# A change to a kernel

A Trainium2 kernel in raw Bass. Each change is traced through the code before it is run; then its result is given, and at the end why.

## The inputs

The reference program's inputs, by name, type and shape:

~~~text
x: float32 [64, 128, 128]
adj: float32 [64, 128, 128]
nodemask: bool [64, 128]
L0_gnn_W: float32 [128, 128]
L0_gnn_b: float32 [128]
L1_gnn_W1: float32 [256, 128]
L1_gnn_b1: float32 [128]
L1_gnn_W2: float32 [128, 128]
L1_gnn_b2: float32 [128]
L1_gnn_gamma: float32 [128]
L1_gnn_beta: float32 [128]
L2_gnn_theta: float32 [128, 128]
L2_gnn_bias: float32 [128]
L3_gnn_W1: float32 [128, 128]
L3_gnn_b1: float32 [128]
L3_gnn_W2: float32 [128, 128]
L3_gnn_b2: float32 [128]
L3_gnn_eps: float32 [1]
~~~

## The kernel

This version passes the check below.

~~~python
from contextlib import ExitStack
import concourse.bass as bass
from concourse import mybir
F32 = mybir.dt.float32
BF16 = mybir.dt.bfloat16
F16 = mybir.dt.float16
U8 = mybir.dt.uint8
ALU = mybir.AluOpType
ACT = mybir.ActivationFunctionType
AX = mybir.AxisListType
P = 128
GRAPHS = 64
EPS = 1e-5
NB = 4
CW = NB * P
SLOTS = 2
ROUNDS = GRAPHS // (NB * SLOTS)
CHUNKS = GRAPHS // NB
UG = 8
GW = UG * P
GROUPS = GRAPHS * P // UG
RING = 4
ITERS = GROUPS // RING
GPG = P // UG
QUAD = 4
QUADS = P // QUAD
PARTS = 3
DVE_UNITS = 1
ACT_UNITS = UG - DVE_UNITS
AHEAD = 3
SZ = 64.0
SW = 64.0
def gnn_stack(nc, x, adj, nodemask, w0, b0, w1, b1, w2, b2, gamma, beta, theta, bias2,
              w31, b31, w32, b32, eps3, out):
    a_scratch = nc.dram_tensor("a_scratch", [GRAPHS, PARTS, P, P], BF16, kind="Internal").ap()
    with ExitStack() as ctx:
        def sb(name, shape, dt=F32):
            return ctx.enter_context(nc.sbuf_tensor(name, shape, dt))
        def sem(name):
            return ctx.enter_context(nc.semaphore(name))
        X = sb("X", [P, GRAPHS * P])
        ADJT = sb("ADJT", [P, GRAPHS * P])
        NAT = sb("NAT", [P, GRAPHS * P])
        BT = sb("BT", [P, GRAPHS * P])
        S = sb("S", [P, GRAPHS])
        DINV = sb("DINV", [P, GRAPHS])
        DSQ = sb("DSQ", [P, GRAPHS])
        MASK = sb("MASK", [P, GRAPHS])
        W0 = sb("W0", [P, P]); W1A = sb("W1A", [P, P]); W1B = sb("W1B", [P, P]); W2 = sb("W2", [P, P])
        W2C = sb("W2C", [P, P])
        NW2C = sb("NW2C", [P, P])
        TH = sb("TH", [P, P]); W31 = sb("W31", [P, P]); W32 = sb("W32", [P, P])
        B0R = sb("B0R", [P, P]); B2R = sb("B2R", [P, P]); BETAR = sb("BETAR", [P, P])
        BIAS2R = sb("BIAS2R", [P, P]); B32R = sb("B32R", [P, P])
        B2C = sb("B2C", [P, P])
        B1 = sb("B1", [P, 1]); NB1 = sb("NB1", [P, 1]); B31 = sb("B31", [P, 1])
        GAM = sb("GAM", [P, 1]); E3 = sb("E3", [P, 1]); E3P1 = sb("E3P1", [P, 1]); EPSC = sb("EPSC", [P, 1])
        MEANS = sb("MEANS", [P, 4])
        IDENT = sb("IDENT", [P, P])
        GAMS = sb("GAMS", [P, 1])
        DIAGE = sb("DIAGE", [P, P])
        NHALF = sb("NHALF", [P, UG])
        MRAW = sb("MRAW", [GRAPHS, P], U8); MROW = sb("MROW", [GRAPHS, P])
        SEL = sb("SEL", [P, QUADS, P], BF16)
        def slots(name, shape, dt=F32):
            return [sb(f"{name}{c}", shape, dt) for c in range(SLOTS)]
        ADJ = slots("ADJ", [P, NB, P])
        H = slots("H", [P, NB, P])
        TT = slots("TT", [P, NB, P])
        T1 = slots("T1", [P, NB, P])
        AF = slots("AF", [P, NB, P])
        APART = slots("APART", [P, NB, PARTS, P], BF16)
        ST = slots("ST", [P, NB, 6]); MV = slots("MV", [P, NB, 2])
        SD = slots("SD", [P, NB]); RS = slots("RS", [P, NB]); NM = slots("NM", [P, NB])
        RSD = slots("RSD", [P, NB]); NMD = slots("NMD", [P, NB])
        HID = sb("HID", [P, RING, UG, P])
        AROWS = sb("AROWS", [P, 2, QUAD * P], BF16)
        ZH = sb("ZH", [P, RING, UG, P], F16)
        ZL = sb("ZL", [P, RING, UG, P], F16)
        JUNK = [t[:].rearrange("p b l -> p (b l)").bitcast(BF16).rearrange("p (u l) -> p u l", l=P) for t in AF]
        STZ = sb("STZ", [P, RING, DVE_UNITS, 6])
        VAR = sb("VAR", [P, RING, UG, 2])
        VE = sb("VE", [P, RING, UG]); RSTD = sb("RSTD", [P, RING, UG]); W32F = sb("W32F", [P, RING, UG])
        W16 = sb("W16", [P, RING, UG, 2], F16)
        PS = ctx.enter_context(nc.psum_tensor("PS", [P, 8, 512], F32))
        def bank(c, k):
            return PS[:, 4 * c + k, :].rearrange("p (b l) -> p b l", b=NB)
        def chunk(t, n):
            return t[:, bass.ds(n * CW, CW)].rearrange("p (b l) -> p b l", b=NB)
        def graph_at(base):
            if isinstance(base, int):
                return base * RING // GPG
            return nc.s_assert_within(base >> 2, 0, GRAPHS - 1,
                                      skip_runtime_bounds_check_because="base is below ITERS")
        def rows4(t):
            return t[:, :].rearrange("p (o l) -> p o l", o=1).broadcast_to([P, NB, P])
        def cols4(t, n):
            return t[:, bass.ds(n * NB, NB)].rearrange("p (b o) -> p b o", o=1).broadcast_to([P, NB, P])
        weights_in = sem("weights_in"); passed = sem("passed")
        const_step = sem("const_step"); pool_const = sem("pool_const"); ident_ready = sem("ident_ready")
        setup_step = sem("setup_step"); setup_done = sem("setup_done")
        mask_turned = sem("mask_turned")
        loaded = [sem(f"loaded{c}") for c in range(SLOTS)]
        reloaded = [sem(f"reloaded{c}") for c in range(SLOTS)]
        a_stored = [sem(f"a_stored{c}") for c in range(SLOTS)]
        out_stored = [sem(f"out_stored{c}") for c in range(SLOTS)]
        class Norm:
            def __init__(self, n):
                self.stats, self.var, self.std, self.rstd, self.scale, self.scaled, self.h = (
                    sem(f"ln{n}_{s}") for s in ("stats", "var", "std", "rstd", "scale", "scaled", "h"))
        ln = [Norm(n) for n in range(4)]
        adj_turned = sem("adj_turned"); adjt_kept = sem("adjt_kept"); rowsum = sem("rowsum")
        l0_agg = sem("l0_agg"); l0_agg_copied = sem("l0_agg_copied"); l0_out = sem("l0_out")
        l0_biased = sem("l0_biased"); x1_ready = sem("x1_ready")
        h_turned = sem("h_turned"); h_turned_copied = sem("h_turned_copied")
        ab_ready = sem("ab_ready"); na_kept = sem("na_kept"); b_kept = sem("b_kept")
        a_prod = sem("a_prod"); a_full = sem("a_full"); a_part0 = sem("a_part0")
        a_rest = sem("a_rest"); a_part1 = sem("a_part1"); a_part2 = sem("a_part2")
        rows_in = sem("rows_in"); hid_ready = sem("hid_ready"); z_ready = sem("z_ready")
        zl_ready = sem("zl_ready")
        act_used = sem("act_used")
        bn_done = sem("bn_done"); var_ready = sem("var_ready")
        weight_step = sem("weight_step"); weight_ready = sem("weight_ready")
        ring_free = sem("ring_free"); u_free = sem("u_free")
        deg_ready = sem("deg_ready"); deg_root = sem("deg_root"); dinv_ready = sem("dinv_ready")
        beta_prod = sem("beta_prod"); beta_added = sem("beta_added"); u_scaled = sem("u_scaled"); u_turned = sem("u_turned")
        x2_ready = sem("x2_ready"); bias_added = sem("bias_added")
        l2_agg = sem("l2_agg"); l2_agg_copied = sem("l2_agg_copied"); l2_out = sem("l2_out")
        l2_normed = sem("l2_normed"); x3_ready = sem("x3_ready")
        l3_agg = sem("l3_agg"); l3_agg_copied = sem("l3_agg_copied"); l3_mid = sem("l3_mid")
        l3_relu = sem("l3_relu"); l3_out = sem("l3_out"); l3_biased = sem("l3_biased")
        l3_masked = sem("l3_masked"); x4_ready = sem("x4_ready")
        WEIGHT_LOADS = 17
        def wait_apart(eng, semaphore, count):
            eng.wait_ge(semaphore, count)
            eng.sem_inc(passed, 1)
        block = ctx.enter_context(nc.Block())
        @block.sync
        def _(sp):
            def column(v):
                return v.rearrange("(p o) -> p o", o=1)
            def everywhere(v):
                return v.rearrange("(o l) -> o l", o=1).broadcast_to([P, P])
            def load(n, c):
                sp.dma_start(chunk(X, n), x[bass.ds(n * NB, NB)].rearrange("b n f -> n b f")).then_inc(loaded[c], 16)
                sp.dma_start(ADJ[c][:], adj[bass.ds(n * NB, NB)].rearrange("b n f -> n b f")).then_inc(loaded[c], 16)
            def store_a(n, c):
                sp.wait_ge(a_part2, n + 1)
                sp.dma_start(a_scratch[bass.ds(n * NB, NB)].rearrange("b t i l -> i (b t) l"),
                             APART[c][:].rearrange("p b t l -> p (b t) l")).then_inc(a_stored[c], 16)
            for c in range(SLOTS):
                load(c, c)
                sp.sem_inc(a_stored[c], 16)
            for dst, src in ((W0, w0), (W1A, w1[0:P]), (W1B, w1[P:2 * P]), (W2, w2), (TH, theta),
                             (W31, w31), (W32, w32), (B0R, everywhere(b0)), (B2R, everywhere(b2)),
                             (BETAR, everywhere(beta)), (BIAS2R, everywhere(bias2)), (B32R, everywhere(b32)),
                             (B1, column(b1)), (B31, column(b31)), (GAM, column(gamma)),
                             (E3, eps3.rearrange("(o l) -> o l", o=1).broadcast_to([P, 1])), (MRAW, nodemask)):
                sp.dma_start(dst[:], src).then_inc(weights_in, 16)
            with sp.Fori(1, ROUNDS) as r:
                for c in range(SLOTS):
                    sp.wait_ge(adj_turned, r * SLOTS + (c + 1 - SLOTS))
                    sp.wait_ge(rowsum, r * SLOTS + (c + 1 - SLOTS))
                    load(r * SLOTS + c, c)
                for c in range(SLOTS):
                    store_a((r - 1) * SLOTS + c, c)
            for c in range(SLOTS):
                store_a((ROUNDS - 1) * SLOTS + c, c)
            for c in range(SLOTS):
                sp.wait_ge(a_stored[c], 16 * (ROUNDS + 1))
            def load_rows(b, slot):
                sp.dma_start(AROWS[0:PARTS * QUADS, slot, :],
                             a_scratch[b].rearrange("t (q s) l -> (t q) (s l)", s=QUAD)).then_inc(rows_in, 16)
            load_rows(0, 0)
            sp.wait_ge(rows_in, 16)
            load_rows(1, 1)
            with sp.Fori(1, GRAPHS // 2) as t:
                for k in range(2):
                    sp.wait_ge(rows_in, t * 32 + 16 * k)
                    sp.wait_ge(z_ready, t * (4 * GPG) + 2 * GPG * (k - 1))
                    load_rows(t * 2 + k, k)
            def reload(n, c):
                sp.dma_start(ADJ[c][:], adj[bass.ds(n * NB, NB)].rearrange("b n f -> n b f")).then_inc(reloaded[c], 16)
            def store_out(n, c):
                sp.wait_ge(x4_ready, n + 1)
                sp.dma_start(out[bass.ds(n * NB, NB)].rearrange("b n f -> n b f"), chunk(X, n)).then_inc(out_stored[c], 16)
            for c in range(SLOTS):
                reload(c, c)
            with sp.Fori(1, ROUNDS) as r:
                for c in range(SLOTS):
                    sp.wait_ge(l3_agg, r * SLOTS + (c + 1 - SLOTS))
                    reload(r * SLOTS + c, c)
                for c in range(SLOTS):
                    store_out((r - 1) * SLOTS + c, c)
            for c in range(SLOTS):
                store_out((ROUNDS - 1) * SLOTS + c, c)
            for c in range(SLOTS):
                sp.wait_ge(out_stored[c], 16 * ROUNDS)
        @block.gpsimd
        def _(pool):
            nc.gpsimd.memset(IDENT[:], 0.0).then_inc(const_step, 1)
            nc.gpsimd.memset(SEL[:], 0.0).then_inc(const_step, 1)
            nc.gpsimd.memset(AROWS[:], 0.0).then_inc(pool_const, 1)
            nc.gpsimd.memset(NHALF[:], -0.5).then_inc(pool_const, 1)
            nc.gpsimd.memset(EPSC[:], EPS).then_inc(pool_const, 1)
            pool.wait_ge(const_step, 2)
            nc.gpsimd.affine_select(out=IDENT[:], in_=IDENT[:], compare_op=ALU.not_equal, fill=1.0, base=0,
                                    pattern=[[-1, P]], channel_multiplier=1).then_inc(ident_ready, 1)
            for t in range(PARTS):
                pool.wait_ge(const_step, 2 + t)
                nc.gpsimd.affine_select(out=SEL[:], in_=SEL[:], compare_op=ALU.not_equal, fill=1.0, base=-QUADS * t,
                                        pattern=[[-1, QUADS], [0, P]], channel_multiplier=1).then_inc(const_step, 1)
            pool.wait_ge(adjt_kept, CHUNKS)
            pool.wait_ge(pool_const, 3)
            with pool.Fori(0, ITERS) as it:
                for s in range(RING):
                    g1 = it * RING + (s + 1)
                    pool.wait_ge(act_used, it * (2 * RING) + 2 * (s + 1))
                    wait_apart(pool, var_ready, g1)
                    nc.gpsimd.tensor_scalar(VE[:, s], VAR[:, s, :, 1], 1.0 / (SZ * SZ * SW * SW), EPS / (SW * SW),
                                            ALU.mult, ALU.add).then_inc(weight_step, 1)
                    pool.wait_ge(weight_step, it * (3 * RING) + (3 * s + 1))
                    nc.gpsimd.tensor_tensor(RSTD[:, s], VE[:, s], NHALF[:], ALU.pow).then_inc(weight_step, 1)
                    pool.wait_ge(weight_step, it * (3 * RING) + (3 * s + 2))
                    turned = ADJT[:, bass.ds(it * (RING * UG) + s * UG, UG)]
                    nc.gpsimd.tensor_tensor(W32F[:, s], RSTD[:, s], turned, ALU.mult)
                    nc.gpsimd.tensor_tensor(W16[:, s, :, 0], RSTD[:, s], turned, ALU.mult).then_inc(weight_step, 1)
                    pool.wait_ge(weight_step, it * (3 * RING) + (3 * s + 3))
                    nc.gpsimd.tensor_tensor(W16[:, s, :, 1], W32F[:, s], W16[:, s, :, 0],
                                            ALU.subtract).then_inc(weight_ready, 1)
            with pool.Fori(0, ROUNDS) as r:
                for c in range(SLOTS):
                    n = r * SLOTS + c
                    if c == 0:
                        pool.wait_ge(rowsum, CHUNKS)
                    nc.gpsimd.tensor_tensor(T1[c][:], rows4(BETAR), cols4(S, n), ALU.mult).then_inc(beta_prod, 1)
                for c in range(SLOTS):
                    n = r * SLOTS + c
                    pool.wait_ge(beta_prod, n + 1)
                    nc.gpsimd.tensor_tensor(chunk(X, n), chunk(X, n), T1[c][:], ALU.add).then_inc(beta_added, 1)
                for c in range(SLOTS):
                    n = r * SLOTS + c
                    wait_apart(pool, ln[2].h, n + 1)
                    nc.gpsimd.tensor_tensor(chunk(X, n), chunk(X, n), rows4(BIAS2R), ALU.add).then_inc(bias_added, 1)
                pool.wait_ge(x4_ready, r * SLOTS + SLOTS)
        @block.scalar
        def _(act):
            def norm_std(L, c, n):
                act.wait_ge(L.var, n + 1)
                nc.scalar.activation(SD[c][:], MV[c][:, :, 1], ACT.Sqrt, bias=EPSC[:, 0:1]).then_inc(L.std, 1)
            def norm_relu(L, c, n, rs, nm, ready):
                wait_apart(act, ready, n + 1)
                for b in range(NB):
                    ins = nc.scalar.activation(H[c][:, b, :], X[:, bass.ds(n * CW + b * P, P)], ACT.Relu,
                                               bias=nm[c][:, b:b + 1], scale=rs[c][:, b:b + 1])
                ins.then_inc(L.h, 1)
            act.wait_ge(pool_const, 3)
            act.wait_ge(setup_done, 1)
            with act.Fori(0, ROUNDS) as r:
                for c in range(SLOTS):
                    n = r * SLOTS + c
                    act.wait_ge(adj_turned, n + 1)
                    nc.scalar.activation(chunk(ADJT, n), bank(c, 0), ACT.Copy).then_inc(adjt_kept, 1)
                for c in range(SLOTS):
                    norm_std(ln[0], c, r * SLOTS + c)
                for c in range(SLOTS):
                    norm_relu(ln[0], c, r * SLOTS + c, RS, NM, ln[0].scale)
                for c in range(SLOTS):
                    n = r * SLOTS + c
                    act.wait_ge(l0_agg, n + 1)
                    nc.scalar.activation(TT[c][:], bank(c, 1), ACT.Copy).then_inc(l0_agg_copied, 1)
                for c in range(SLOTS):
                    norm_std(ln[1], c, r * SLOTS + c)
                for c in range(SLOTS):
                    norm_relu(ln[1], c, r * SLOTS + c, RS, NM, ln[1].scale)
                for c in range(SLOTS):
                    n = r * SLOTS + c
                    act.wait_ge(h_turned, n + 1)
                    nc.scalar.activation(TT[c][:], bank(c, 3), ACT.Copy).then_inc(h_turned_copied, 1)
                for c in range(SLOTS):
                    n = r * SLOTS + c
                    act.wait_ge(ab_ready, n + 1)
                    nc.scalar.activation(H[c][:], bank(c, 0), ACT.Identity, bias=NB1[:, 0:1], scale=-1.0)
                    nc.scalar.activation(chunk(NAT, n), bank(c, 0), ACT.Identity, bias=NB1[:, 0:1],
                                         scale=-1.0).then_inc(na_kept, 1)
                for c in range(SLOTS):
                    n = r * SLOTS + c
                    act.wait_ge(a_full, n + 1)
                    act.wait_ge(a_stored[c], r * 16 + 16)
                    nc.scalar.activation(APART[c][:, :, 0, :], AF[c][:], ACT.Copy).then_inc(a_part0, 1)
                for c in range(SLOTS):
                    n = r * SLOTS + c
                    act.wait_ge(a_rest, n + 1)
                    nc.scalar.activation(APART[c][:, :, 1, :], T1[c][:], ACT.Copy).then_inc(a_part1, 1)
            with act.Fori(0, ITERS) as it:
                for s in range(RING):
                    zb = 2 * (s % 2)
                    act.wait_ge(z_ready, it * (2 * RING) + 2 * (s + 1))
                    act.wait_ge(ring_free, it * RING + (s + 1))
                    nc.scalar.activation(ZH[:, s].rearrange("p u l -> p (u l)"),
                                         PS[:, zb:zb + 2, :].rearrange("p a l -> p (a l)"), ACT.Copy)
                    for u in range(ACT_UNITS):
                        ins = nc.scalar.activation(JUNK[s % 2][:, u, :], PS[:, zb + u // QUAD, (u % QUAD) * P:(u % QUAD + 1) * P],
                                                   ACT.Square, scale=float(P) ** -0.5,
                                                   accum_out=VAR[:, s, u, 1:2])
                        if u in (QUAD - 1, ACT_UNITS - 1):
                            ins.then_inc(act_used, 1)
            act.wait_ge(deg_ready, 1)
            nc.scalar.activation(DSQ[:], DINV[:], ACT.Sqrt).then_inc(deg_root, 1)
            act.wait_ge(u_free, GROUPS // 2 + 2)
            with act.Fori(0, ROUNDS) as r:
                for c in range(SLOTS):
                    n = r * SLOTS + c
                    nc.scalar.activation(AF[c][:], chunk(NAT, n), ACT.Copy, scale=GAMS[:, 0:1]).then_inc(u_scaled, 1)
                for c in range(SLOTS):
                    norm_std(ln[2], c, r * SLOTS + c)
                for c in range(SLOTS):
                    norm_relu(ln[2], c, r * SLOTS + c, RSD, NMD, ln[2].scaled)
                for c in range(SLOTS):
                    n = r * SLOTS + c
                    act.wait_ge(l2_agg, n + 1)
                    nc.scalar.activation(TT[c][:], bank(c, 1), ACT.Copy).then_inc(l2_agg_copied, 1)
                for c in range(SLOTS):
                    norm_std(ln[3], c, r * SLOTS + c)
                for c in range(SLOTS):
                    norm_relu(ln[3], c, r * SLOTS + c, RS, NM, ln[3].scale)
                for c in range(SLOTS):
                    n = r * SLOTS + c
                    act.wait_ge(l3_agg, n + 1)
                    nc.scalar.activation(TT[c][:], bank(c, 3), ACT.Copy).then_inc(l3_agg_copied, 1)
                for c in range(SLOTS):
                    n = r * SLOTS + c
                    act.wait_ge(l3_mid, n + 1)
                    nc.scalar.activation(AF[c][:], bank(c, 0), ACT.Relu, bias=B31[:, 0:1]).then_inc(l3_relu, 1)
                act.wait_ge(l3_out, r * SLOTS + SLOTS)
        @block.vector
        def _(dve):
            def norm_stats(L, c, n):
                for b in range(NB):
                    ins = nc.vector.bn_stats(ST[c][:, b, :], X[:, bass.ds(n * CW + b * P, P)])
                ins.then_inc(L.stats, 1)
            def norm_var(L, c, n):
                wait_apart(dve, L.stats, n + 1)
                for b in range(NB):
                    ins = nc.vector.bn_aggr(MV[c][:, b, :], ST[c][:, b, :])
                ins.then_inc(L.var, 1)
            def norm_rstd(L, c, n):
                dve.wait_ge(L.std, n + 1)
                nc.vector.reciprocal(RS[c][:], SD[c][:]).then_inc(L.rstd, 1)
            def norm_shift(L, c, n):
                dve.wait_ge(L.rstd, n + 1)
                nc.vector.scalar_tensor_tensor(out=NM[c][:], in0=MV[c][:, :, 0], scalar=-1.0, in1=RS[c][:],
                                               op0=ALU.mult, op1=ALU.mult).then_inc(L.scale, 1)
            dve.wait_ge(weights_in, 16 * WEIGHT_LOADS)
            nc.vector.tensor_reduce(MEANS[:, 0:1], W2[:], AX.X, ALU.add)
            nc.vector.tensor_reduce(MEANS[:, 1:2], B2R[:], AX.X, ALU.add)
            nc.vector.tensor_scalar(NB1[:], B1[:], -1.0, None, ALU.mult)
            nc.vector.tensor_copy(MROW[:], MRAW[:])
            nc.vector.tensor_scalar(E3P1[:], E3[:], 1.0, None, ALU.add).then_inc(setup_step, 1)
            dve.wait_ge(setup_step, 1)
            nc.vector.tensor_scalar(MEANS[:, 2:4], MEANS[:, 0:2], 1.0 / P, None, ALU.mult).then_inc(setup_step, 1)
            dve.wait_ge(setup_step, 2)
            dve.wait_ge(ident_ready, 1)
            nc.vector.tensor_scalar(W2C[:], W2[:], MEANS[:, 2:3], SZ, ALU.subtract, ALU.mult)
            nc.vector.tensor_scalar(NW2C[:], W2[:], MEANS[:, 2:3], -SZ, ALU.subtract, ALU.mult)
            nc.vector.tensor_scalar(B2C[:], B2R[:], MEANS[:, 3:4], SZ, ALU.subtract, ALU.mult)
            nc.vector.tensor_scalar(GAMS[:], GAM[:], 1.0 / (SZ * SW), None, ALU.mult)
            nc.vector.tensor_scalar(DIAGE[:], IDENT[:], E3P1[:, 0:1], None, ALU.mult).then_inc(setup_done, 1)
            with dve.Fori(0, ROUNDS) as r:
                for c in range(SLOTS):
                    dve.wait_ge(loaded[c], r * 32 + 32)
                    norm_stats(ln[0], c, r * SLOTS + c)
                for c in range(SLOTS):
                    norm_var(ln[0], c, r * SLOTS + c)
                for c in range(SLOTS):
                    n = r * SLOTS + c
                    nc.vector.tensor_reduce(S[:, bass.ds(n * NB, NB)], ADJ[c][:], AX.X, ALU.add).then_inc(rowsum, 1)
                for c in range(SLOTS):
                    norm_rstd(ln[0], c, r * SLOTS + c)
                for c in range(SLOTS):
                    norm_shift(ln[0], c, r * SLOTS + c)
                for c in range(SLOTS):
                    n = r * SLOTS + c
                    dve.wait_ge(l0_out, n + 1)
                    nc.vector.tensor_tensor(T1[c][:], bank(c, 2), rows4(B0R), ALU.add).then_inc(l0_biased, 1)
                for c in range(SLOTS):
                    n = r * SLOTS + c
                    dve.wait_ge(l0_biased, n + 1)
                    nc.vector.scalar_tensor_tensor(out=chunk(X, n), in0=T1[c][:], scalar=0.0, in1=chunk(X, n),
                                                   op0=ALU.max, op1=ALU.add).then_inc(x1_ready, 1)
                for c in range(SLOTS):
                    wait_apart(dve, x1_ready, r * SLOTS + (c + 1))
                    norm_stats(ln[1], c, r * SLOTS + c)
                for c in range(SLOTS):
                    norm_var(ln[1], c, r * SLOTS + c)
                for c in range(SLOTS):
                    norm_rstd(ln[1], c, r * SLOTS + c)
                for c in range(SLOTS):
                    norm_shift(ln[1], c, r * SLOTS + c)
                for c in range(SLOTS):
                    n = r * SLOTS + c
                    dve.wait_ge(ab_ready, n + 1)
                    nc.vector.tensor_copy(chunk(BT, n), bank(c, 1)).then_inc(b_kept, 1)
                for c in range(SLOTS):
                    n = r * SLOTS + c
                    dve.wait_ge(a_prod, n + 1)
                    nc.vector.tensor_tensor(AF[c][:], bank(c, 2), rows4(B2C), ALU.add).then_inc(a_full, 1)
                for c in range(SLOTS):
                    n = r * SLOTS + c
                    dve.wait_ge(a_part0, n + 1)
                    nc.vector.tensor_tensor(T1[c][:], AF[c][:], APART[c][:, :, 0, :], ALU.subtract).then_inc(a_rest, 1)
                for c in range(SLOTS):
                    n = r * SLOTS + c
                    dve.wait_ge(a_part1, n + 1)
                    nc.vector.tensor_tensor(APART[c][:, :, 2, :], T1[c][:], APART[c][:, :, 1, :],
                                            ALU.subtract).then_inc(a_part2, 1)
            def hidden(base, k, q):
                a = NAT[:, bass.ds(base * (RING * UG) + (k * UG + q * QUAD), QUAD)]
                b = BT[:, bass.ds(graph_at(base) * P, P)]
                nc.vector.tensor_tensor(HID[:, k, q * QUAD:(q + 1) * QUAD],
                                        a.rearrange("p (u o) -> p u o", o=1).broadcast_to([P, QUAD, P]),
                                        b.rearrange("p (o j) -> p o j", o=1).broadcast_to([P, QUAD, P]),
                                        ALU.max).then_inc(hid_ready, 1)
            def keep_u(it, pair):
                dve.wait_ge(ring_free, it * RING + (2 * pair + 2 + RING))
                nc.vector.tensor_reduce(NAT[:, bass.ds(it * (RING * UG) + pair * 2 * UG, 2 * UG)],
                                        PS[:, 6 + pair, 0:4 * UG].rearrange("p (i t) -> p i t", t=2),
                                        AX.X, ALU.add).then_inc(u_free, 1)
            def group(it, s, ahead, keep):
                def low_part(q):
                    dve.wait_ge(act_used, it * (2 * RING) + (2 * s + 1 + q))
                    units = slice(QUAD * q, QUAD * (q + 1))
                    nc.vector.tensor_tensor(ZL[:, s, units].rearrange("p u l -> p (u l)"), PS[:, zb + q, :],
                                            ZH[:, s, units].rearrange("p u l -> p (u l)"),
                                            ALU.subtract).then_inc(zl_ready, 1)
                zb = 2 * (s % 2)
                low_part(0)
                if ahead:
                    hidden(it + (s + AHEAD) // RING, (s + AHEAD) % RING, 0)
                low_part(1)
                for u in range(DVE_UNITS):
                    col = (ACT_UNITS + u) % QUAD * P
                    ins = nc.vector.bn_stats(STZ[:, s, u, :], PS[:, zb + 1, col:col + P])
                ins.then_inc(bn_done, 1)
                if ahead:
                    hidden(it + (s + AHEAD) // RING, (s + AHEAD) % RING, 1)
                if keep and s % 2 == 0:
                    keep_u(it - 1, s // 2)
                wait_apart(dve, bn_done, it * RING + (s + 1))
                for u in range(DVE_UNITS):
                    ins = nc.vector.bn_aggr(VAR[:, s, ACT_UNITS + u, :], STZ[:, s, u, :])
                ins.then_inc(var_ready, 1)
            dve.sem_inc(u_free, 2)
            dve.wait_ge(na_kept, CHUNKS)
            dve.wait_ge(b_kept, CHUNKS)
            for k in range(AHEAD):
                for q in range(2):
                    hidden(0, k, q)
            for s in range(RING):
                group(0, s, True, False)
            with dve.Fori(1, ITERS - 1) as it:
                for s in range(RING):
                    group(it, s, True, True)
            for s in range(RING):
                group(ITERS - 1, s, s + AHEAD < RING, True)
            for pair in range(2):
                keep_u(ITERS - 1, pair)
            dve.wait_ge(rowsum, CHUNKS)
            nc.vector.tensor_scalar(DINV[:], S[:], 1.0, None, ALU.add).then_inc(deg_ready, 1)
            dve.wait_ge(deg_root, 1)
            nc.vector.reciprocal(DINV[:], DSQ[:]).then_inc(dinv_ready, 1)
            dve.wait_ge(mask_turned, 1)
            nc.vector.tensor_copy(MASK[:], PS[:, 7, 0:GRAPHS]).then_inc(setup_step, 1)
            with dve.Fori(0, ROUNDS) as r:
                for c in range(SLOTS):
                    n = r * SLOTS + c
                    dve.wait_ge(u_turned, n + 1)
                    dve.wait_ge(beta_added, n + 1)
                    nc.vector.tensor_tensor(chunk(X, n), chunk(X, n), bank(c, 0), ALU.add).then_inc(x2_ready, 1)
                for c in range(SLOTS):
                    wait_apart(dve, x2_ready, r * SLOTS + (c + 1))
                    norm_stats(ln[2], c, r * SLOTS + c)
                for c in range(SLOTS):
                    norm_var(ln[2], c, r * SLOTS + c)
                for c in range(SLOTS):
                    norm_rstd(ln[2], c, r * SLOTS + c)
                for c in range(SLOTS):
                    norm_shift(ln[2], c, r * SLOTS + c)
                for c in range(SLOTS):
                    n = r * SLOTS + c
                    dve.wait_ge(ln[2].scale, n + 1)
                    dve.wait_ge(dinv_ready, 1)
                    nc.vector.tensor_tensor(RSD[c][:], RS[c][:], DINV[:, bass.ds(n * NB, NB)], ALU.mult)
                    nc.vector.tensor_tensor(NMD[c][:], NM[c][:], DINV[:, bass.ds(n * NB, NB)],
                                            ALU.mult).then_inc(ln[2].scaled, 1)
                for c in range(SLOTS):
                    n = r * SLOTS + c
                    dve.wait_ge(l2_out, n + 1)
                    nc.vector.tensor_tensor(T1[c][:], bank(c, 2), cols4(DINV, n), ALU.mult).then_inc(l2_normed, 1)
                for c in range(SLOTS):
                    n = r * SLOTS + c
                    dve.wait_ge(l2_normed, n + 1)
                    dve.wait_ge(bias_added, n + 1)
                    nc.vector.tensor_tensor(chunk(X, n), T1[c][:], chunk(X, n), ALU.add).then_inc(x3_ready, 1)
                for c in range(SLOTS):
                    wait_apart(dve, x3_ready, r * SLOTS + (c + 1))
                    norm_stats(ln[3], c, r * SLOTS + c)
                for c in range(SLOTS):
                    norm_var(ln[3], c, r * SLOTS + c)
                for c in range(SLOTS):
                    norm_rstd(ln[3], c, r * SLOTS + c)
                for c in range(SLOTS):
                    norm_shift(ln[3], c, r * SLOTS + c)
                for c in range(SLOTS):
                    n = r * SLOTS + c
                    dve.wait_ge(l3_out, n + 1)
                    nc.vector.tensor_tensor(T1[c][:], bank(c, 1), rows4(B32R), ALU.add).then_inc(l3_biased, 1)
                for c in range(SLOTS):
                    n = r * SLOTS + c
                    dve.wait_ge(l3_biased, n + 1)
                    dve.wait_ge(setup_step, 3)
                    nc.vector.tensor_tensor(T1[c][:], T1[c][:], cols4(MASK, n), ALU.mult).then_inc(l3_masked, 1)
                for c in range(SLOTS):
                    n = r * SLOTS + c
                    dve.wait_ge(l3_masked, n + 1)
                    nc.vector.tensor_tensor(chunk(X, n), T1[c][:], chunk(X, n), ALU.add).then_inc(x4_ready, 1)
        @block.tensor
        def _(pe):
            def four(dst, c, lhs, rhs, *more):
                pairs = [(lhs, rhs), *more]
                for b in range(NB):
                    for k, (l, m) in enumerate(pairs):
                        ins = nc.tensor.matmul(dst[:, b, :], l(b), m(b), start=(k == 0), stop=(k == len(pairs) - 1))
                return ins
            def graph_of(t, n):
                return lambda b: t[:, bass.ds(n * CW + b * P, P)]
            pe.wait_ge(ident_ready, 1)
            pe.wait_ge(setup_done, 1)
            with pe.Fori(0, ROUNDS) as r:
                for c in range(SLOTS):
                    n = r * SLOTS + c
                    pe.wait_ge(loaded[c], r * 32 + 32)
                    for b in range(NB):
                        ins = nc.tensor.transpose(bank(c, 0)[:, b, :], ADJ[c][:, b, :], IDENT[:])
                    ins.then_inc(adj_turned, 1)
                for c in range(SLOTS):
                    n = r * SLOTS + c
                    pe.wait_ge(adjt_kept, n + 1)
                    pe.wait_ge(ln[0].h, n + 1)
                    four(bank(c, 1), c, lambda b: H[c][:, b, :], graph_of(ADJT, n)).then_inc(l0_agg, 1)
                for c in range(SLOTS):
                    n = r * SLOTS + c
                    pe.wait_ge(l0_agg_copied, n + 1)
                    four(bank(c, 2), c, lambda b: TT[c][:, b, :], lambda b: W0[:]).then_inc(l0_out, 1)
                for c in range(SLOTS):
                    n = r * SLOTS + c
                    pe.wait_ge(ln[1].h, n + 1)
                    for b in range(NB):
                        ins = nc.tensor.transpose(bank(c, 3)[:, b, :], H[c][:, b, :], IDENT[:])
                    ins.then_inc(h_turned, 1)
                for c in range(SLOTS):
                    n = r * SLOTS + c
                    pe.wait_ge(h_turned_copied, n + 1)
                    ht = TT[c][:].rearrange("p b l -> p (b l)")
                    nc.tensor.matmul(PS[:, 4 * c, :], W1A[:], ht, start=True, stop=True)
                    nc.tensor.matmul(PS[:, 4 * c + 1, :], W1B[:], ht, start=True, stop=True).then_inc(ab_ready, 1)
                for c in range(SLOTS):
                    n = r * SLOTS + c
                    pe.wait_ge(na_kept, n + 1)
                    for b in range(NB):
                        ins = nc.tensor.matmul(bank(c, 2)[:, b, :], H[c][:, b, :], NW2C[:], start=True, stop=True)
                    ins.then_inc(a_prod, 1)
                pe.wait_ge(b_kept, r * SLOTS + SLOTS)
                pe.wait_ge(a_full, r * SLOTS + SLOTS)
            def product(base, k, first=False):
                graph = graph_at(base)
                if k == 0:
                    pe.wait_ge(rows_in, graph * 16 + 16)
                for q in range(2):
                    pe.wait_ge(hid_ready, base * (2 * RING) + (2 * k + q + 1))
                    if not first and q == 0:
                        pe.wait_ge(zl_ready, base * (2 * RING) + (2 * k - 3))
                    if not first and q == 1:
                        pe.wait_ge(bn_done, base * RING + (k - 1))
                    zq = PS[:, 2 * (k % 2) + q, :]
                    nc.tensor.matmul(zq, SEL[:, bass.ds((base & 3) * (2 * RING) + (2 * k + q), 1), :].rearrange("p o j -> p (o j)"),
                                     AROWS[:, bass.ds(graph & 1, 1), :].rearrange("p o l -> p (o l)"),
                                     start=True, stop=False, skip_group_check=True)
                    for u in range(QUAD):
                        ins = nc.tensor.matmul(zq[:, u * P:(u + 1) * P], HID[:, k, QUAD * q + u, :], W2C[:],
                                               start=False, stop=(u == QUAD - 1), skip_group_check=True)
                    ins.then_inc(z_ready, 1)
            def weighted_sum(base, k):
                pe.wait_ge(weight_ready, base * RING + (k + 1))
                pe.wait_ge(zl_ready, base * (2 * RING) + (2 * k + 2))
                if k % 2 == 0:
                    pe.wait_ge(u_free, base * 2 + (k // 2 + 1))
                for u in range(UG):
                    col = 2 * ((k % 2) * UG + u)
                    nc.tensor.matmul(PS[:, 6 + k // 2, col:col + 2], ZH[:, k, u, :], W16[:, k, u, :],
                                     start=True, stop=False, skip_group_check=True)
                    ins = nc.tensor.matmul(PS[:, 6 + k // 2, col:col + 1], ZL[:, k, u, :], W16[:, k, u, 0:1],
                                           start=False, stop=True, skip_group_check=True)
                ins.then_inc(ring_free, 1)
            pe.wait_ge(pool_const, 3)
            pe.wait_ge(const_step, 2 + PARTS)
            pe.sem_inc(ring_free, RING)
            product(0, 0, first=True)
            product(0, 1, first=True)
            product(0, 2)
            with pe.Fori(0, ITERS - 1) as it:
                for s in range(RING):
                    product(it + (s + 3) // RING, (s + 3) % RING)
                    weighted_sum(it, s)
            product(ITERS - 1, RING - 1)
            for s in range(RING):
                weighted_sum(ITERS - 1, s)
            pe.wait_ge(bn_done, GROUPS)
            pe.wait_ge(u_free, GROUPS // 2 + 2)
            nc.tensor.transpose(PS[:, 7, 0:GRAPHS], MROW[:], IDENT[0:GRAPHS, 0:GRAPHS]).then_inc(mask_turned, 1)
            pe.wait_ge(setup_step, 3)
            with pe.Fori(0, ROUNDS) as r:
                for c in range(SLOTS):
                    n = r * SLOTS + c
                    pe.wait_ge(u_scaled, n + 1)
                    for b in range(NB):
                        ins = nc.tensor.transpose(bank(c, 0)[:, b, :], AF[c][:, b, :], IDENT[:])
                    ins.then_inc(u_turned, 1)
                for c in range(SLOTS):
                    n = r * SLOTS + c
                    pe.wait_ge(ln[2].h, n + 1)
                    four(bank(c, 1), c, lambda b: H[c][:, b, :], graph_of(ADJT, n),
                         (lambda b: H[c][:, b, :], lambda b: IDENT[:])).then_inc(l2_agg, 1)
                for c in range(SLOTS):
                    n = r * SLOTS + c
                    pe.wait_ge(l2_agg_copied, n + 1)
                    four(bank(c, 2), c, lambda b: TT[c][:, b, :], lambda b: TH[:]).then_inc(l2_out, 1)
                for c in range(SLOTS):
                    n = r * SLOTS + c
                    pe.wait_ge(ln[3].h, n + 1)
                    pe.wait_ge(reloaded[c], r * 16 + 16)
                    four(bank(c, 3), c, lambda b: H[c][:, b, :], lambda b: ADJ[c][:, b, :],
                         (lambda b: H[c][:, b, :], lambda b: DIAGE[:])).then_inc(l3_agg, 1)
                for c in range(SLOTS):
                    n = r * SLOTS + c
                    pe.wait_ge(l3_agg_copied, n + 1)
                    nc.tensor.matmul(PS[:, 4 * c, :], W31[:], TT[c][:].rearrange("p b l -> p (b l)"),
                                     start=True, stop=True).then_inc(l3_mid, 1)
                for c in range(SLOTS):
                    n = r * SLOTS + c
                    pe.wait_ge(l3_relu, n + 1)
                    four(bank(c, 1), c, lambda b: AF[c][:, b, :], lambda b: W32[:]).then_inc(l3_out, 1)
                pe.wait_ge(l3_biased, r * SLOTS + SLOTS)
_ARGS = ["x", "adj", "nodemask", "L0_gnn_W", "L0_gnn_b", "L1_gnn_W1", "L1_gnn_b1", "L1_gnn_W2", "L1_gnn_b2",
         "L1_gnn_gamma", "L1_gnn_beta", "L2_gnn_theta", "L2_gnn_bias", "L3_gnn_W1", "L3_gnn_b1", "L3_gnn_W2",
         "L3_gnn_b2", "L3_gnn_eps"]
def kernel(**inputs):
    import numpy as _np
    import concourse.bacc as _bacc
    from concourse import mybir as _mybir
    from concourse.bass_utils import run_bass_kernel_spmd as _run
    nc = _bacc.Bacc("TRN2", target_bir_lowering=False, num_devices=1)
    arrays, args = {}, []
    for name in _ARGS:
        a = _np.ascontiguousarray(inputs[name])
        if a.dtype == _np.bool_:
            a = a.view(_np.uint8)
        arrays[f"in_{name}"] = a
        args.append(nc.dram_tensor(f"in_{name}", a.shape, _mybir.dt.from_np(a.dtype), kind="ExternalInput").ap())
    out = nc.dram_tensor("out_x", (GRAPHS, P, P), F32, kind="ExternalOutput").ap()
    gnn_stack(nc, *args, out)
    r = _run(nc, [arrays], core_ids=[0])
    return r.results[0]["out_x"]
~~~

## The check

Each version is built for the chip and then run in the instruction-level simulator with its race detector on. The run must end, and the outputs must be finite and agree with the reference within bounds. A version can fail by a data race, a semaphore race, a deadlock, NaN or inf, wrong values, a read of memory that it has not written, or a refusal by the build. The simulator fills memory that was never written with NaN and refuses most reads of bytes that still belong to an earlier tile. The race detector takes semaphore waits and drains, with what follows from them, as order. Queue order serves between TensorE's matmuls and transposes, except in the row-tile case below; on another engine it does not order a compute instruction's write after an earlier compute instruction's read, whatever the distance. It also counts as data races, when nothing orders them, two engines on one PSUM bank and 32-partition quadrant, reads included; two matmuls from different row tiles of one tiling mode into one bank and quadrant; and two Pool instructions in which different Q7 cores both read or both write the same 16 partitions, the cores being counted from each operand's start partition. A wait on an engine's compute instruction covers its earlier compute instructions. Most reads of SBUF or PSUM bytes last written under another tensor's name are refused, padding included.

## Change 1, to the kernel above

~~~diff
--- before.py
+++ after.py
@@ -13,7 +13,7 @@
 EPS = 1e-5
 NB = 4
 CW = NB * P
-SLOTS = 2
+SLOTS = 4
 ROUNDS = GRAPHS // (NB * SLOTS)
 CHUNKS = GRAPHS // NB
 UG = 8
@@ -62,29 +62,33 @@
         NHALF = sb("NHALF", [P, UG])
         MRAW = sb("MRAW", [GRAPHS, P], U8); MROW = sb("MROW", [GRAPHS, P])
         SEL = sb("SEL", [P, QUADS, P], BF16)
-        def slots(name, shape, dt=F32):
-            return [sb(f"{name}{c}", shape, dt) for c in range(SLOTS)]
-        ADJ = slots("ADJ", [P, NB, P])
-        H = slots("H", [P, NB, P])
-        TT = slots("TT", [P, NB, P])
-        T1 = slots("T1", [P, NB, P])
-        AF = slots("AF", [P, NB, P])
-        APART = slots("APART", [P, NB, PARTS, P], BF16)
+        RINGS = 4 * SLOTS * CW
+        ARENA = sb("ARENA", [P, RINGS + SLOTS * CW + SLOTS * CW * PARTS // 2])
+        def share(first, words, dt=F32):
+            t = ARENA[:, first:first + words]
+            return t if dt == F32 else t.bitcast(dt)
+        H, TT, T1, AF = ([share((k * SLOTS + c) * CW, CW).rearrange("p (b l) -> p b l", b=NB) for c in range(SLOTS)]
+                         for k in range(4))
+        ADJ = [share(RINGS + c * CW, CW).rearrange("p (b l) -> p b l", b=NB) for c in range(SLOTS)]
+        APART = [share(RINGS + SLOTS * CW + c * CW * PARTS // 2, CW * PARTS // 2, BF16)
+                 .rearrange("p (b t l) -> p b t l", b=NB, t=PARTS) for c in range(SLOTS)]
+        def slots(name, shape):
+            return [sb(f"{name}{c}", shape) for c in range(SLOTS)]
         ST = slots("ST", [P, NB, 6]); MV = slots("MV", [P, NB, 2])
         SD = slots("SD", [P, NB]); RS = slots("RS", [P, NB]); NM = slots("NM", [P, NB])
         RSD = slots("RSD", [P, NB]); NMD = slots("NMD", [P, NB])
-        HID = sb("HID", [P, RING, UG, P])
+        HID = share(0, RING * GW).rearrange("p (r u j) -> p r u j", r=RING, u=UG)
+        ZH = share(RING * GW, RING * GW // 2, F16).rearrange("p (r u l) -> p r u l", r=RING, u=UG)
+        ZL = share(RING * GW * 3 // 2, RING * GW // 2, F16).rearrange("p (r u l) -> p r u l", r=RING, u=UG)
+        JUNK = share(RINGS + SLOTS * CW, ACT_UNITS * P, BF16).rearrange("p (r u l) -> p r u l", r=2, u=ACT_UNITS)
         AROWS = sb("AROWS", [P, 2, QUAD * P], BF16)
-        ZH = sb("ZH", [P, RING, UG, P], F16)
-        ZL = sb("ZL", [P, RING, UG, P], F16)
-        JUNK = [t[:].rearrange("p b l -> p (b l)").bitcast(BF16).rearrange("p (u l) -> p u l", l=P) for t in AF]
         STZ = sb("STZ", [P, RING, DVE_UNITS, 6])
         VAR = sb("VAR", [P, RING, UG, 2])
         VE = sb("VE", [P, RING, UG]); RSTD = sb("RSTD", [P, RING, UG]); W32F = sb("W32F", [P, RING, UG])
         W16 = sb("W16", [P, RING, UG, 2], F16)
         PS = ctx.enter_context(nc.psum_tensor("PS", [P, 8, 512], F32))
         def bank(c, k):
-            return PS[:, 4 * c + k, :].rearrange("p (b l) -> p b l", b=NB)
+            return PS[:, 2 * c + k, :].rearrange("p (b l) -> p b l", b=NB)
         def chunk(t, n):
             return t[:, bass.ds(n * CW, CW)].rearrange("p (b l) -> p b l", b=NB)
         def graph_at(base):
@@ -210,6 +214,16 @@
                 pool.wait_ge(const_step, 2 + t)
                 nc.gpsimd.affine_select(out=SEL[:], in_=SEL[:], compare_op=ALU.not_equal, fill=1.0, base=-QUADS * t,
                                         pattern=[[-1, QUADS], [0, P]], channel_multiplier=1).then_inc(const_step, 1)
+            with pool.Fori(0, ROUNDS) as r:
+                for c in range(SLOTS):
+                    n = r * SLOTS + c
+                    pool.wait_ge(a_part0, n + 1)
+                    nc.gpsimd.tensor_tensor(T1[c][:], AF[c][:], APART[c][:, :, 0, :], ALU.subtract).then_inc(a_rest, 1)
+                for c in range(SLOTS):
+                    n = r * SLOTS + c
+                    pool.wait_ge(a_part1, n + 1)
+                    nc.gpsimd.tensor_tensor(APART[c][:, :, 2, :], T1[c][:], APART[c][:, :, 1, :],
+                                            ALU.subtract).then_inc(a_part2, 1)
             pool.wait_ge(adjt_kept, CHUNKS)
             pool.wait_ge(pool_const, 3)
             with pool.Fori(0, ITERS) as it:
@@ -276,7 +290,7 @@
                 for c in range(SLOTS):
                     n = r * SLOTS + c
                     act.wait_ge(h_turned, n + 1)
-                    nc.scalar.activation(TT[c][:], bank(c, 3), ACT.Copy).then_inc(h_turned_copied, 1)
+                    nc.scalar.activation(TT[c][:], bank(c, 1), ACT.Copy).then_inc(h_turned_copied, 1)
                 for c in range(SLOTS):
                     n = r * SLOTS + c
                     act.wait_ge(ab_ready, n + 1)
@@ -292,6 +306,8 @@
                     n = r * SLOTS + c
                     act.wait_ge(a_rest, n + 1)
                     nc.scalar.activation(APART[c][:, :, 1, :], T1[c][:], ACT.Copy).then_inc(a_part1, 1)
+            for c in range(SLOTS):
+                act.wait_ge(a_stored[c], 16 * (ROUNDS + 1))
             with act.Fori(0, ITERS) as it:
                 for s in range(RING):
                     zb = 2 * (s % 2)
@@ -300,7 +316,7 @@
                     nc.scalar.activation(ZH[:, s].rearrange("p u l -> p (u l)"),
                                          PS[:, zb:zb + 2, :].rearrange("p a l -> p (a l)"), ACT.Copy)
                     for u in range(ACT_UNITS):
-                        ins = nc.scalar.activation(JUNK[s % 2][:, u, :], PS[:, zb + u // QUAD, (u % QUAD) * P:(u % QUAD + 1) * P],
+                        ins = nc.scalar.activation(JUNK[:, s % 2, u, :], PS[:, zb + u // QUAD, (u % QUAD) * P:(u % QUAD + 1) * P],
                                                    ACT.Square, scale=float(P) ** -0.5,
                                                    accum_out=VAR[:, s, u, 1:2])
                         if u in (QUAD - 1, ACT_UNITS - 1):
@@ -327,7 +343,7 @@
                 for c in range(SLOTS):
                     n = r * SLOTS + c
                     act.wait_ge(l3_agg, n + 1)
-                    nc.scalar.activation(TT[c][:], bank(c, 3), ACT.Copy).then_inc(l3_agg_copied, 1)
+                    nc.scalar.activation(TT[c][:], bank(c, 1), ACT.Copy).then_inc(l3_agg_copied, 1)
                 for c in range(SLOTS):
                     n = r * SLOTS + c
                     act.wait_ge(l3_mid, n + 1)
@@ -382,7 +398,7 @@
                 for c in range(SLOTS):
                     n = r * SLOTS + c
                     dve.wait_ge(l0_out, n + 1)
-                    nc.vector.tensor_tensor(T1[c][:], bank(c, 2), rows4(B0R), ALU.add).then_inc(l0_biased, 1)
+                    nc.vector.tensor_tensor(T1[c][:], bank(c, 0), rows4(B0R), ALU.add).then_inc(l0_biased, 1)
                 for c in range(SLOTS):
                     n = r * SLOTS + c
                     dve.wait_ge(l0_biased, n + 1)
@@ -404,16 +420,7 @@
                 for c in range(SLOTS):
                     n = r * SLOTS + c
                     dve.wait_ge(a_prod, n + 1)
-                    nc.vector.tensor_tensor(AF[c][:], bank(c, 2), rows4(B2C), ALU.add).then_inc(a_full, 1)
-                for c in range(SLOTS):
-                    n = r * SLOTS + c
-                    dve.wait_ge(a_part0, n + 1)
-                    nc.vector.tensor_tensor(T1[c][:], AF[c][:], APART[c][:, :, 0, :], ALU.subtract).then_inc(a_rest, 1)
-                for c in range(SLOTS):
-                    n = r * SLOTS + c
-                    dve.wait_ge(a_part1, n + 1)
-                    nc.vector.tensor_tensor(APART[c][:, :, 2, :], T1[c][:], APART[c][:, :, 1, :],
-                                            ALU.subtract).then_inc(a_part2, 1)
+                    nc.vector.tensor_tensor(AF[c][:], bank(c, 0), rows4(B2C), ALU.add).then_inc(a_full, 1)
             def hidden(base, k, q):
                 a = NAT[:, bass.ds(base * (RING * UG) + (k * UG + q * QUAD), QUAD)]
                 b = BT[:, bass.ds(graph_at(base) * P, P)]
@@ -453,6 +460,8 @@
             dve.sem_inc(u_free, 2)
             dve.wait_ge(na_kept, CHUNKS)
             dve.wait_ge(b_kept, CHUNKS)
+            dve.wait_ge(a_prod, CHUNKS)
+            dve.wait_ge(a_part2, CHUNKS)
             for k in range(AHEAD):
                 for q in range(2):
                     hidden(0, k, q)
@@ -496,7 +505,7 @@
                 for c in range(SLOTS):
                     n = r * SLOTS + c
                     dve.wait_ge(l2_out, n + 1)
-                    nc.vector.tensor_tensor(T1[c][:], bank(c, 2), cols4(DINV, n), ALU.mult).then_inc(l2_normed, 1)
+                    nc.vector.tensor_tensor(T1[c][:], bank(c, 0), cols4(DINV, n), ALU.mult).then_inc(l2_normed, 1)
                 for c in range(SLOTS):
                     n = r * SLOTS + c
                     dve.wait_ge(l2_normed, n + 1)
@@ -551,24 +560,24 @@
                 for c in range(SLOTS):
                     n = r * SLOTS + c
                     pe.wait_ge(l0_agg_copied, n + 1)
-                    four(bank(c, 2), c, lambda b: TT[c][:, b, :], lambda b: W0[:]).then_inc(l0_out, 1)
+                    four(bank(c, 0), c, lambda b: TT[c][:, b, :], lambda b: W0[:]).then_inc(l0_out, 1)
                 for c in range(SLOTS):
                     n = r * SLOTS + c
                     pe.wait_ge(ln[1].h, n + 1)
                     for b in range(NB):
-                        ins = nc.tensor.transpose(bank(c, 3)[:, b, :], H[c][:, b, :], IDENT[:])
+                        ins = nc.tensor.transpose(bank(c, 1)[:, b, :], H[c][:, b, :], IDENT[:])
                     ins.then_inc(h_turned, 1)
                 for c in range(SLOTS):
                     n = r * SLOTS + c
                     pe.wait_ge(h_turned_copied, n + 1)
                     ht = TT[c][:].rearrange("p b l -> p (b l)")
-                    nc.tensor.matmul(PS[:, 4 * c, :], W1A[:], ht, start=True, stop=True)
-                    nc.tensor.matmul(PS[:, 4 * c + 1, :], W1B[:], ht, start=True, stop=True).then_inc(ab_ready, 1)
+                    nc.tensor.matmul(PS[:, 2 * c, :], W1A[:], ht, start=True, stop=True)
+                    nc.tensor.matmul(PS[:, 2 * c + 1, :], W1B[:], ht, start=True, stop=True).then_inc(ab_ready, 1)
                 for c in range(SLOTS):
                     n = r * SLOTS + c
                     pe.wait_ge(na_kept, n + 1)
                     for b in range(NB):
-                        ins = nc.tensor.matmul(bank(c, 2)[:, b, :], H[c][:, b, :], NW2C[:], start=True, stop=True)
+                        ins = nc.tensor.matmul(bank(c, 0)[:, b, :], H[c][:, b, :], NW2C[:], start=True, stop=True)
                     ins.then_inc(a_prod, 1)
                 pe.wait_ge(b_kept, r * SLOTS + SLOTS)
                 pe.wait_ge(a_full, r * SLOTS + SLOTS)
@@ -634,17 +643,17 @@
                 for c in range(SLOTS):
                     n = r * SLOTS + c
                     pe.wait_ge(l2_agg_copied, n + 1)
-                    four(bank(c, 2), c, lambda b: TT[c][:, b, :], lambda b: TH[:]).then_inc(l2_out, 1)
+                    four(bank(c, 0), c, lambda b: TT[c][:, b, :], lambda b: TH[:]).then_inc(l2_out, 1)
                 for c in range(SLOTS):
                     n = r * SLOTS + c
                     pe.wait_ge(ln[3].h, n + 1)
                     pe.wait_ge(reloaded[c], r * 16 + 16)
-                    four(bank(c, 3), c, lambda b: H[c][:, b, :], lambda b: ADJ[c][:, b, :],
+                    four(bank(c, 1), c, lambda b: H[c][:, b, :], lambda b: ADJ[c][:, b, :],
                          (lambda b: H[c][:, b, :], lambda b: DIAGE[:])).then_inc(l3_agg, 1)
                 for c in range(SLOTS):
                     n = r * SLOTS + c
                     pe.wait_ge(l3_agg_copied, n + 1)
-                    nc.tensor.matmul(PS[:, 4 * c, :], W31[:], TT[c][:].rearrange("p b l -> p (b l)"),
+                    nc.tensor.matmul(PS[:, 2 * c, :], W31[:], TT[c][:].rearrange("p b l -> p (b l)"),
                                      start=True, stop=True).then_inc(l3_mid, 1)
                 for c in range(SLOTS):
                     n = r * SLOTS + c
~~~

### Trace

**Step 1. Hunks in order.**
- `SLOTS` 2 to 4: `ROUNDS` becomes 64/(4·4) = 4, `CHUNKS` stays 16, and the per-slot semaphores become four each.
- One tensor `ARENA` holds H, TT, T1, AF, ADJ and APART as views. HID, ZH, ZL and JUNK become views of the same words.
- `bank(c, k)` becomes PSUM bank 2c+k.
- Pool gains a first loop that makes `a_rest` and `a_part2`. It writes T1 and APART and waits on `a_part0` and `a_part1`.
- ACT: `h_turned` is copied from bank(c,1); a wait on `a_stored` precedes the ring loop; JUNK is indexed `[:, s % 2, u, :]`; `l3_agg` is copied from bank(c,1).
- DVE: l0 and A are read from bank(c,0); its two subtract loops go, with their waits on `a_part0` and `a_part1`; waits on `a_prod` and `a_part2` are added; l2 is read from bank(c,0).
- PE: destinations move from bank 2 to 0 and from 3 to 1, and `4 * c` becomes `2 * c`.

**Step 2. Space.** ARENA is 8192 + 2048 + 3072 = 13312 words, or 53248 bytes. X, ADJT, NAT and BT take 131072; S, DINV, DSQ and MASK 1024; eighteen 512-byte rows 9216; SEL 8192; AROWS 2048. The rest is about 2 KB. The sum is near 206700 bytes, against about 212992 usable (the Trainium skill's SBUF page gives roughly 208 KiB). It fits, with more than 5 KiB spare.

**Step 3. Arena map in words.** H[c] is 0–2047, TT 2048–4095, T1 4096–6143, AF 6144–8191, ADJ 8192–10239, APART 10240–13311. HID takes 4·1024 = 4096 words, exactly H and TT. ZH takes 2048 words from 4096, exactly T1; each ring slot is 8·128·2 = 2048 bytes, or 512 words, so `ZH[:, s]` is T1[s]. ZL is exactly AF. JUNK is 2·7·128 bf16, or 896 words, inside APART. All carry one tensor name, so no foreign-name read arises.

**Step 4. PSUM in the first phase, slot c.** Does folding four banks to two lose an order?
- Bank 2c: the ADJ transpose is read by ACT (`adjt_kept`), and PE waits on it before l0_agg, hence before `l0_out` into 2c. DVE reads that. W1A into 2c follows PE's `ln[1].h` wait; ACT got there through `ln[1].scale`, which DVE raised after `l0_biased`. ACT then reads 2c twice, and `a_prod` waits on `na_kept`.
- Bank 2c+1: l0_agg, then `l0_agg_copied`, then the h transpose, then `h_turned_copied`, then W1B, read by DVE under `b_kept`.
- The round ends with `pe.wait_ge(b_kept, r * SLOTS + SLOTS)` and the same on `a_full`. These close the banks.

**Step 5. Pool's new operands.** T1, AF and APART are SBUF, all starting at partition 0, so each Q7 core keeps its own 16 partitions. `a_part0` follows `a_full`, so AF is written. T1 in the second loop is ordered by `a_part1`, which ACT raises after waiting on `a_rest`. Legal, and initialised.

**Step 6. Who orders the next overwrite of T1?** Pool's `a_part2` instruction reads T1[c] in round r−1. In round r DVE writes it:
`nc.vector.tensor_tensor(T1[c][:], bank(c, 0), rows4(B0R), ALU.add)`.
Take r = 1, c = 0. Pool reads T1[0], and its completion raises `a_part2` to 1. DVE's waits before its write are `loaded[0]` to `loaded[3]` ≥ 64, `ln[0].stats`, `ln[0].std`, `ln[0].rstd` and `l0_out` ≥ 5.
- `l0_out` 5 comes from PE, after `l0_agg_copied` 5 from ACT. ACT's earlier round-0 work includes `a_part1`, so ACT's own read of T1 is covered, and so is Pool's `a_rest` subtract. Pool's `a_part2` subtract comes after `a_part1`, so it is not.
- `loaded[0]` ≥ 64 comes from SP's `load(4, 0)`. SP's body for r = 1 issues all loads first and only then `store_a(0, 0)`, which holds `sp.wait_ge(a_part2, n + 1)`. Load 4 therefore carries nothing from `a_part2`.
- ACT's `a_stored` wait in round 1 stands before `a_part0`, after DVE's l0 write.

No chain reaches the write. A middle round, r = 2, gains SP's waits for round 0, because load 8 follows `store_a(0, 0)`; round 1's read stays open. The removed DVE loop had the read on DVE itself, and DVE's later self-wait `wait_apart(dve, L.stats, n + 1)` covered it. On Pool that cover is gone. This is an unordered read and write of T1 across two engines.

**Step 7. AF and APART over rounds.** AF is read by Pool in the `a_rest` subtract; ACT waits on `a_rest` before its next-round work, which leads to `a_full`, so AF is ordered. APART's part 0 write waits on `a_stored` ≥ r·16+16, met only by the previous store, which followed `a_part2`. Both close.

**Step 8. Entry to the ring phase.** HID over H and TT: `dve.wait_ge(a_prod, CHUNKS)` covers PE's last reads and, through `na_kept`, ACT's writes. ZL over AF: `dve.wait_ge(a_part2, CHUNKS)`. ZH over T1 and JUNK over APART: `act.wait_ge(a_stored[c], 16 * (ROUNDS + 1))` = 80 = 16 + 4·16, reachable and following all of `a_part2`. Entry is ordered, and no cycle forms, since SP's stores need only Pool.

**Step 9. Exit from the ring phase.** ACT's AF and H writes follow `u_free` at GROUPS // 2 + 2, which covers the last weighted sums. What of Pool? After the last `weight_ready` it waits only on `rowsum` and writes T1[c] as `beta_prod`. T1[3] is `ZH[:, 3]`, which PE's `weighted_sum(ITERS - 1, 3)` reads after that very `weight_ready`. Pool has no wait on `ring_free` there. A second unordered pair, created by the alias: Pool's write against PE's read.

**Step 10. Third-phase banks.** u_turned uses 2c, l2_agg 2c+1, l2_out 2c, l3_agg 2c+1, l3_mid 2c, l3_out 2c+1. Each rewrite follows a copy or a norm chain: l2_out, for instance, follows `ln[2].h`, which is after DVE's x2 read. The mask in bank 7 is read before `setup_step` 3, which PE awaits. Nothing further appears.

**Step 11. Weighing.** Two data races remain. The earlier is T1 in round 1: Pool's `a_part2` read against DVE's l0 write. Timing probably separates them widely, but the detector accepts only semaphore waits and drains, with what follows from them, and none orders this pair. The `beta_prod` write over ZH is a later one, with the two accesses close in time. The forecast is a data race.

Verdict before the run: it fails with a data race (chance of passing: 4 in 100).

### Result

The version failed with a data race.

~~~text
RaceCondition: Single-core race (core 0)
WRITE(ARENA) without proper synchronization with prior op READ(ARENA) which is Pool instruction #20, but this WRITE is only synchronized with Pool instructions through #19.
Prior Instruction I-442 :  PL TensorTensor wait:S[a_part1]>=R[Pool_tmp_425] out=[dt.bfloat16@ARENA_set+20736:[[26624, 128], [384, 4], [1, 128]]] in=[dt.float32@ARENA_set+4096:[[13312, 128], [1, 512]], dt.bfloat16@ARENA_set+20608:[[26624, 128], [384, 4], [1, 128]]] op=AluOpType.subtract  update:S[a_part2]++1
Current Instruction I-1431 : DVE TensorTensor wait:S[l0_out]>=R[DVE_tmp_1269] out=[dt.float32@ARENA_set+4096:[[13312, 128], [1, 512]]] in=[dt.float32@PS_set:[[4096, 128], [1, 512]], dt.float32@B0R_set:[[128, 128], [0, 4], [1, 128]]] op=AluOpType.add  update:S[l0_biased]++1
~~~

## Why change 1 failed

Another version passed the same check. Against the failing version:

~~~diff
--- before.py
+++ after.py
@@ -218,11 +218,11 @@
                 for c in range(SLOTS):
                     n = r * SLOTS + c
                     pool.wait_ge(a_part0, n + 1)
-                    nc.gpsimd.tensor_tensor(T1[c][:], AF[c][:], APART[c][:, :, 0, :], ALU.subtract).then_inc(a_rest, 1)
+                    nc.gpsimd.tensor_tensor(AF[c][:], AF[c][:], APART[c][:, :, 0, :], ALU.subtract).then_inc(a_rest, 1)
                 for c in range(SLOTS):
                     n = r * SLOTS + c
                     pool.wait_ge(a_part1, n + 1)
-                    nc.gpsimd.tensor_tensor(APART[c][:, :, 2, :], T1[c][:], APART[c][:, :, 1, :],
+                    nc.gpsimd.tensor_tensor(APART[c][:, :, 2, :], AF[c][:], APART[c][:, :, 1, :],
                                             ALU.subtract).then_inc(a_part2, 1)
             pool.wait_ge(adjt_kept, CHUNKS)
             pool.wait_ge(pool_const, 3)
@@ -242,6 +242,7 @@
                     pool.wait_ge(weight_step, it * (3 * RING) + (3 * s + 3))
                     nc.gpsimd.tensor_tensor(W16[:, s, :, 1], W32F[:, s], W16[:, s, :, 0],
                                             ALU.subtract).then_inc(weight_ready, 1)
+            pool.wait_ge(u_free, GROUPS // 2 + 2)
             with pool.Fori(0, ROUNDS) as r:
                 for c in range(SLOTS):
                     n = r * SLOTS + c
@@ -294,18 +295,18 @@
                 for c in range(SLOTS):
                     n = r * SLOTS + c
                     act.wait_ge(ab_ready, n + 1)
+                    act.wait_ge(a_stored[c], r * 16 + 16)
                     nc.scalar.activation(H[c][:], bank(c, 0), ACT.Identity, bias=NB1[:, 0:1], scale=-1.0)
                     nc.scalar.activation(chunk(NAT, n), bank(c, 0), ACT.Identity, bias=NB1[:, 0:1],
                                          scale=-1.0).then_inc(na_kept, 1)
                 for c in range(SLOTS):
                     n = r * SLOTS + c
                     act.wait_ge(a_full, n + 1)
-                    act.wait_ge(a_stored[c], r * 16 + 16)
                     nc.scalar.activation(APART[c][:, :, 0, :], AF[c][:], ACT.Copy).then_inc(a_part0, 1)
                 for c in range(SLOTS):
                     n = r * SLOTS + c
                     act.wait_ge(a_rest, n + 1)
-                    nc.scalar.activation(APART[c][:, :, 1, :], T1[c][:], ACT.Copy).then_inc(a_part1, 1)
+                    nc.scalar.activation(APART[c][:, :, 1, :], AF[c][:], ACT.Copy).then_inc(a_part1, 1)
             for c in range(SLOTS):
                 act.wait_ge(a_stored[c], 16 * (ROUNDS + 1))
             with act.Fori(0, ITERS) as it:
~~~

Pool reads `T1[c]` in `nc.gpsimd.tensor_tensor(APART[c][:, :, 2, :], T1[c][:], ...)`, and no wait orders that read before the next round's `T1[c][:], bank(c, 0), rows4(B0R)` write on DVE. The message names slot 0: I-442 reads ARENA+4096 and I-1431 writes it. I-1431's wait, `l0_out`, traces back through PE to ACT. ACT raised `a_part1` only after `a_rest`, so the chain covers Pool through the `a_rest` subtracts (#19) but not #20, which runs after `a_part1`. SP's `load(r * SLOTS + c, c)` comes before `store_a`, so `loaded` does not carry `a_part2` of the previous round. In the passing kernel the read was on DVE itself, and later DVE self-waits such as `wait_apart(dve, L.stats, n + 1)` covered it.

The repair makes Pool and ACT use `AF[c]`, so T1 loses its Pool reader in that phase. AF's next write follows `a_prod`, `na_kept` and the moved `act.wait_ge(a_stored[c], r * 16 + 16)`; that store followed `a_part2`. This is a cure by real order.

The deciding rule comes from the check: between these engines only semaphore waits and drains, with what follows from them, count as order. The Trainium skill's overview says unsynchronised access by independent engines is a real hazard. Nothing in the code makes Pool finish that read before DVE's write on a chip, but a long chain separates the pair, so whether harm occurs is unclear (not run).

The trace in hindsight. Step 6 decided it, with the exact pair, slot and missing `a_part2` link. The result settles step 6's point that `a_rest` is covered and `a_part2` is not: "through #19". Step 9's second fault was not run. The code supports it: Pool writes T1 over ZH after `rowsum` with no `ring_free` wait. ACT's last `ring_free` wait, 1024 with 4 given at the start, covers 1020 of the 1024 sums, so all four last ZH slots stay open, T1[3] among them. The passing version closes this with `pool.wait_ge(u_free, GROUPS // 2 + 2)`, 514, reached after the last `keep_u`. Step 11's remarks on time between accesses are guesses.

To carry over. When a reader of a reused buffer moves to another engine, follow the next round's overwrite back through its waits to that reader's own completion increment, a later compute increment of that engine or a drain of it, since an earlier increment from the same engine does not cover it. When buffers of two phases are made to alias, check each engine's first write of the next phase in the same way.
